# A change to a kernel

A Trainium2 kernel in Tile for eight cores. Each change is traced through the code before it is run; then its result is given, and at the end why.

## The inputs

From the reference program:

~~~python
kernel_name = 'mk_adaln_d1_jaxref_r8_f70f1d'
~~~

The reference program's inputs, by name, type and shape, before any split over the cores:

~~~text
L0_attn_q: bfloat16 [16, 256, 128]
L0_attn_Wq: bfloat16 [128, 128]
L0_attn_bq: bfloat16 [128]
L0_attn_Wk: bfloat16 [128, 128]
L0_attn_bk: bfloat16 [128]
L0_attn_Wv: bfloat16 [128, 128]
L0_attn_bv: bfloat16 [128]
L0_attn_Wo: bfloat16 [128, 128]
L0_attn_bo: bfloat16 [128]
L0_attn_rel_table: bfloat16 [129, 8]
L0_ffn_rw1: bfloat16 [128, 512]
L0_ffn_rb1: bfloat16 [512]
L0_ffn_rw2: bfloat16 [512, 8]
L0_ffn_rb2: bfloat16 [8]
L0_ffn_w1: bfloat16 [8, 128, 512]
L0_ffn_b1: bfloat16 [8, 512]
L0_ffn_w2: bfloat16 [8, 512, 128]
L0_ffn_b2: bfloat16 [8, 128]
L0_c: bfloat16 [16, 128]
L0_wmod: bfloat16 [128, 768]
~~~

## The kernel

This version passes the check below.

~~~python
import numpy as np
import ml_dtypes
import concourse.bass as bass
from concourse import mybir
AF = mybir.ActivationFunctionType
OP = mybir.AluOpType
F32 = mybir.dt.float32
BF = mybir.dt.bfloat16
CORES = ("core_a", "core_b", "hbm")
EPS = 1e-5
BOUND2 = 5625.0
def input_shard_spec():
    return {"L0_attn_q": (CORES, None, None), "L0_c": (CORES, None)}
def _consts():
    p = np.arange(128)
    ident = np.eye(128, dtype=np.float32)
    maskq = (p[:, None] // 8 == np.arange(16)[None, :]).astype(np.float32)
    maskb = np.repeat(maskq, 32, axis=1)
    expand = np.zeros((128, 16, 8, 4), np.float32)
    for h in range(16):
        for d in range(8):
            expand[h * 8 + d, h, d, :] = 1.0
    maskr = (3 - (p[:, None] % 4) == np.arange(4)[None, :]).astype(np.float32)
    allc = np.concatenate([ident, expand.reshape(128, 512), maskr, maskb], axis=1)
    return allc.astype(ml_dtypes.bfloat16)
def kernel(tc, ins, outs):
    nc = tc.nc
    x, c = ins["L0_attn_q"], ins["L0_c"]
    cb_np = _consts()
    NCB = cb_np.shape[1]
    cb_d = nc.inline_tensor(cb_np, name="const_bf")
    sync, act, pool, dve, pe = nc.sync, nc.scalar, nc.gpsimd, nc.vector, nc.tensor
    ISQ = float(1.0 / np.sqrt(8.0))
    with tc.sbuf_pool(name="sb", bufs=1) as sb, tc.sbuf_pool(name="wk", bufs=2) as wk, \
            tc.psum_pool(name="psS", bufs=3) as psS, tc.psum_pool(name="psM", bufs=2) as psM, \
            tc.tile_pool(name="dr", bufs=1, space=bass.MemoryType.DRAM) as dr, \
            tc.manual_schedule(engines={mybir.EngineType.PE, mybir.EngineType.DVE, mybir.EngineType.Activation}):
        def S_(name):
            return psS.tile([128, 1024], F32, name=name, tag="S")
        def M_(name, dt=F32, cols=512):
            return psM.tile([128, cols], dt, name=name, tag="M")
        named = {}
        def T_(name, shape, dt=F32):
            if name not in named:
                named[name] = sb.tile(shape, dt, name=name)
            return named[name]
        act.preload_act_table_set("natural_log_exp_and_others")
        xt = T_("xt", [128, 2, 2, 128], BF)
        sync.dma_start(out=xt[:], in_=x[:, :, :].rearrange("b (p t) e -> p b t e", t=2))
        cT_in = T_("cT_in", [128, 2], BF)
        bqkv = T_("bqkv", [128, 3], BF)
        relT = T_("relT", [8, 129], BF)
        cb = T_("cb", [128, NCB], BF)
        wmod = T_("wmod", [128, 768], BF)
        wq, wkk, wv, wo = (T_(n, [128, 128], BF) for n in ("wq", "wkk", "wv", "wo"))
        with nc.allow_non_contiguous_dma(reason="small transposed tables"):
            act.dma_start(out=cT_in[:], in_=c[:, :].rearrange("b e -> e b"))
            act.dma_start(out=relT[:], in_=ins["L0_attn_rel_table"][:, :].rearrange("r d -> d r"))
            sync.dma_start(out=wmod[:], in_=ins["L0_wmod"][:, :])
            act.dma_start(out=cb[:], in_=cb_d[:, :])
            sync.dma_start(out=wq[:], in_=ins["L0_attn_Wq"][:, :])
            sync.dma_start(out=wkk[:], in_=ins["L0_attn_Wk"][:, :])
            for i, n in enumerate(("bq", "bk", "bv")):
                sync.dma_start(out=bqkv[:, i:i + 1], in_=ins["L0_attn_" + n][:].rearrange("(e o) -> e o", o=1))
        sync.dma_start(out=wv[:], in_=ins["L0_attn_Wv"][:, :])
        sync.dma_start(out=wo[:], in_=ins["L0_attn_Wo"][:, :])
        rext = T_("rext", [8, 512], BF)
        pool.tensor_copy(rext[:, 191:320], relT[:, :])
        pool.tensor_copy(rext[:, 0:191], relT[:, 0:1].to_broadcast([8, 191]))
        pool.tensor_copy(rext[:, 320:512], relT[:, 128:129].to_broadcast([8, 192]))
        rext_d = dr.tile([8, 512], BF, name="rext_d")
        sync.dma_start(out=rext_d[:], in_=rext[:])
        MW = 496
        Mt = T_("Mt", [128, MW], BF)
        src = rext_d[:]
        for g in range(4):
            sk = bass.AP(tensor=src.tensor, offset=src.offset + 4 * (3 - g), ap=[[512, 8], [1, 4], [1, MW]])
            sync.dma_start(out=Mt[32 * g:32 * g + 32, :], in_=sk)
        bo_row = T_("bo_row", [1, 128], BF)
        sync.dma_start(out=bo_row[:], in_=ins["L0_attn_bo"][:].rearrange("(o e) -> o e", o=1))
        b1x = T_("b1x", [128, 9, 256], BF)
        for r in range(4):
            lo = 256 * (r % 2)
            sync.dma_start(out=b1x[32 * r:32 * r + 1, 0:8, :],
                           in_=ins["L0_ffn_b1"][:, lo:lo + 256].rearrange("(o k) f -> o k f", o=1))
            sync.dma_start(out=b1x[32 * r:32 * r + 1, 8, :],
                           in_=ins["L0_ffn_rb1"][lo:lo + 256].rearrange("(o f) -> o f", o=1))
        b2 = T_("b2", [8, 128], BF)
        sync.dma_start(out=b2[:], in_=ins["L0_ffn_b2"][:, :])
        rb2 = T_("rb2", [1, 8], BF)
        sync.dma_start(out=rb2[:], in_=ins["L0_ffn_rb2"][:].rearrange("(o e) -> o e", o=1))
        rw1 = T_("rw1", [128, 512], BF)
        sync.dma_start(out=rw1[:], in_=ins["L0_ffn_rw1"][:, :])
        rw2 = T_("rw2", [128, 4, 8], BF)
        sync.dma_start(out=rw2[:], in_=ins["L0_ffn_rw2"][:, :].rearrange("(c p) e -> p c e", p=128))
        w1 = T_("w1", [128, 8, 512], BF)
        w2 = T_("w2", [128, 8, 4, 128], BF)
        for e in range(0, 8, 2):
            sync.dma_start(out=w1[:, e:e + 2, :], in_=ins["L0_ffn_w1"][e:e + 2, :, :].rearrange("k e f -> e k f"))
            sync.dma_start(out=w2[:, e:e + 2], in_=ins["L0_ffn_w2"][e:e + 2, :, :].rearrange("k (c p) f -> p k c f", p=128))
        ident = cb[:, 0:128]
        expand = cb[:, 128:640].rearrange("p (h r) -> p h r", h=16)
        maskr = cb[:, 640:644]
        maskb = cb[:, 644:1156].rearrange("p (h n) -> p h n", h=16)
        epsT = T_("epsT", [128, 1])
        dve.memset(epsT[:], EPS)
        ones = T_("ones", [128, 512], BF)
        pool.memset(ones[:], 1.0)
        vA = T_("vA", [128, 4, 16, 9], BF)
        pool.memset(vA[:], 1.0)
        nhalf = T_("nhalf", [128, 2])
        pool.memset(nhalf[:], -0.5)
        def ln_stats(src, name):
            st, mv = T_(name + "_st", [128, 2, 6]), T_(name + "_mv", [128, 2, 2])
            for t in range(2):
                dve.bn_stats(st[:, t], src[:, t])
            for t in range(2):
                dve.bn_aggr(mv[:, t], st[:, t])
            return mv
        def ln_rstd(mv, name, on_pool):
            rs = T_(name + "_rs", [128, 2])
            if on_pool:
                dve.tensor_scalar(rs[:], mv[:, :, 1], EPS, None, op0=OP.add)
                pool.tensor_tensor(rs[:], rs[:], nhalf[:], op=OP.pow)
            else:
                act.activation(rs[:], mv[:, :, 1], AF.Ln, bias=epsT[:])
                act.activation(rs[:], rs[:], AF.Exp, scale=-0.5)
            return rs
        def ln_apply(out, src, mv, rs, t):
            dve.tensor_scalar(out[:, t], src[:, t], mv[:, t, 0:1], rs[:, t:t + 1], op0=OP.subtract, op1=OP.mult)
        def burn(out, n, lhsT, rhs, cols):
            for i in range(n):
                pe.matmul(out[:, 0:cols], lhsT=lhsT, rhs=rhs, start=True, stop=True)
        sp0 = S_("sp")
        burn(sp0, 3, xt[:, 0, 0], xt[:].rearrange("p b t e -> p (b t e)"), 512)
        pm = M_("pm")
        mv0 = ln_stats(xt[:, 0], "ln1_0")
        rs0 = ln_rstd(mv0, "ln1_0", False)
        mv1 = ln_stats(xt[:, 1], "ln1_1")
        sg = T_("sg", [128, 2])
        act.activation(sg[:], cT_in[:], AF.Exp, scale=-1.0)
        rs1 = ln_rstd(mv1, "ln1_1", False)
        nmr = T_("nmr", [128, 2])
        xn = [T_("xn%d" % b, [128, 2, 128], BF) for b in range(2)]
        ln_apply(xn[0], xt[:, 0], mv0, rs0, 0)
        dve.tensor_scalar(sg[:], sg[:], 1.0, None, op0=OP.add)
        dve.reciprocal(sg[:], sg[:])
        sc = T_("sc", [128, 2], BF)
        ln_apply(xn[0], xt[:, 0], mv0, rs0, 1)
        dve.tensor_tensor(sc[:], sg[:], cT_in[:], op=OP.mult)
        dve.tensor_tensor(nmr[:], mv1[:, :, 0], rs1[:], op=OP.mult)
        dve.tensor_scalar(nmr[:], nmr[:], -1.0, None, op0=OP.mult)
        for t in range(2):
            act.activation(xn[1][:, t], xt[:, 1, t], AF.Identity, bias=nmr[:, t:t + 1], scale=rs1[:, t:t + 1])
        scr = T_("scr", [128, 2, 128], BF)
        pool.tensor_copy(scr[:], sc[:].unsqueeze(2).to_broadcast([128, 2, 128]))
        bqF = T_("bqF", [128, 3])
        pool.tensor_copy(bqF[:], bqkv[:])
        bkc = T_("bkc", [128, 1])
        pool.tensor_scalar(bkc[:], bqF[:, 1:2], ISQ, None, op0=OP.mult)
        modc = T_("modc", [128, 4, 2])
        hT = T_("hT", [128, 512], BF)
        qT = T_("qT", [128, 4, 4, 32], BF)
        kT = T_("kT", [128, 512], BF)
        pTs, pqks = {}, {}
        prb = S_("prb")
        def norm_T(b):
            pTs[b] = prb[:, 512:768] if b else M_("pT")[:, 0:256]
            for t in range(2):
                pe.matmul(pTs[b].rearrange("e (p t) -> e t p", t=2)[:, t], lhsT=xn[b][:, t], rhs=ident,
                          start=True, stop=True)
        def norm_mod(b, split):
            hb, pT = hT[:, 256 * b:256 * b + 256], pTs[b]
            n = split
            act.activation(hb[:, n:256], pT[:, n:256], AF.Identity, bias=modc[:, 0, b:b + 1], scale=modc[:, 1, b:b + 1])
            if n:
                dve.tensor_scalar(hb[:, 0:n], pT[:, 0:n], modc[:, 1, b:b + 1], modc[:, 0, b:b + 1], op0=OP.mult, op1=OP.add)
        def proj_mm(b):
            hb = hT[:, 256 * b:256 * b + 256]
            pqks[b] = prb[:, 0:512] if b else M_("pqk")[:]
            pe.matmul(pqks[b][:, 0:256], lhsT=wq[:], rhs=hb, start=True, stop=True)
            pe.matmul(pqks[b][:, 256:512], lhsT=wkk[:], rhs=hb, start=True, stop=True)
        def q_evict(b, n_act):
            pqv = pqks[b][:, 0:256].rearrange("p (k a r c) -> p k r a c", k=2, a=8, r=4)
            for ah in range(2):
                o = qT[:, :, 2 * b + ah].rearrange("p r (a c) -> p r a c", c=4)
                if ah >= 2 - n_act:
                    act.activation(o, pqv[:, ah], AF.Identity, bias=bqF[:, 0:1])
                else:
                    dve.tensor_scalar(o, pqv[:, ah], bqF[:, 0:1], None, op0=OP.add)
        def k_evict(b):
            act.activation(kT[:, 256 * b:256 * b + 256], pqks[b][:, 256:512], AF.Identity, bias=bkc[:], scale=ISQ)
        qB = T_("qB", [128, 4, 4, 16, 32], BF)
        def mask_q(k, gp):
            dve.tensor_tensor(qB[:, k, 2 * gp:2 * gp + 2], qT[:, 2 * gp:2 * gp + 2, k].unsqueeze(2).to_broadcast([128, 2, 16, 32]),
                              maskb.unsqueeze(1).to_broadcast([128, 2, 16, 32]), op=OP.mult)
        identF = T_("identF", [128, 128])
        pool.tensor_copy(identF[:], ident)
        qRa = T_("qR", [128, 2, 16, 16, 4], BF)
        qR = [qRa[:, b] for b in range(2)]
        prs = {}
        def rel_mm(b, half):
            pr = prs[b, half] = M_("pr")
            for h in range(8):
                for g in range(4):
                    pe.matmul(pr[32 * g:32 * g + 32, h * 64:h * 64 + 64], lhsT=expand[:, 8 * half + h, :],
                              rhs=qT[:, g, 2 * b:2 * b + 2], start=True, stop=True, tile_position=(0, 32 * g))
        def rel_mask(b, half):
            dve.tensor_tensor(qR[b][:, 8 * half:8 * half + 8], prs[b, half][:].rearrange("p (h n c) -> p h n c", h=8, c=4),
                              maskr.unsqueeze(1).unsqueeze(1).to_broadcast([128, 8, 16, 4]), op=OP.mult)
        pvs = {}
        def val_mm(b):
            pvs[b] = prb[:, 768:1024] if b == 0 else M_("pvv")[:, 0:256]
            for i in range(2):
                pe.matmul(pvs[b][:, i * 128:(i + 1) * 128], lhsT=hT[:, b * 256 + i * 128:b * 256 + (i + 1) * 128],
                          rhs=wv[:], start=True, stop=True)
        def val_evict(b):
            o, i_ = vA[:, 2 * b:2 * b + 2, :, 0:8], pvs[b].rearrange("p (i h d) -> p i h d", i=2, h=16)
            if b == 0:
                act.activation(o, i_, AF.Copy)
            else:
                dve.tensor_copy(o, i_)
        for i, k in enumerate((0, 1, 3, 4)):
            pe.matmul(pm[:, 2 * i:2 * i + 2], lhsT=wmod[:, 128 * k:128 * k + 128], rhs=sc[:], start=True, stop=(i % 2 == 0))
            if i % 2:
                pe.matmul(pm[:, 2 * i:2 * i + 2], lhsT=ones[0:1, 0:128], rhs=ones[0:1, 0:2], start=False, stop=True)
        norm_T(0)
        dve.tensor_copy(modc[:], pm[:, 0:8].rearrange("p (k b) -> p k b", k=4))
        norm_mod(0, 128)
        pg = sp0[:, 0:512]
        for b in range(2):
            for i, k in enumerate((2, 5)):
                pe.matmul(pg[:, (i * 2 + b) * 128:(i * 2 + b + 1) * 128], lhsT=scr[:, b, :],
                          rhs=wmod[:, 128 * k:128 * k + 128], start=True, stop=True)
        gate = T_("gate", [128, 2, 2, 128])
        wog = T_("wog", [128, 2, 128], BF)
        bog = T_("bog", [1, 2, 128], BF)
        graw, hi, sel = T_("graw", [128, 512]), T_("g_hi", [128, 512]), T_("g_sel", [128, 512])
        gf = gate[:].rearrange("p a b e -> p (a b e)")
        proj_mm(0)
        norm_T(1)
        norm_mod(1, 0)
        q_evict(0, 1)
        k_evict(0)
        proj_mm(1)
        q_evict(1, 2)
        k_evict(1)
        act.activation(graw[:], pg, AF.Copy)
        pool.tensor_scalar(sel[:], graw[:], 0.0, None, op0=OP.is_ge)
        pool.tensor_scalar(hi[:], graw[:], 0.25, None, op0=OP.max)
        pool.tensor_scalar(graw[:], graw[:], -0.25, None, op0=OP.min)
        pool.tensor_tensor(hi[:], hi[:], graw[:], op=OP.subtract)
        pool.tensor_tensor(hi[:], hi[:], sel[:], op=OP.mult)
        pool.tensor_tensor(gf, hi[:], graw[:], op=OP.add)
        for b in range(2):
            pool.tensor_tensor(wog[:, b], wo[:], gate[:, 0, b], op=OP.mult)
            pool.tensor_tensor(bog[:, b], bo_row[:], gate[0:1, 0, b], op=OP.mult)
        mask_q(0, 0)
        rel_mm(0, 0)
        rel_mm(0, 1)
        rel_mask(0, 0)
        rel_mask(0, 1)
        val_mm(0)
        val_evict(0)
        cT = T_("cT", [128, 512], BF)
        eTs = {}
        sps = {}
        def unit_qk(k, jh, gp, warm, first=True):
            b = k // 2
            if first and jh == 0 and gp == 0:
                eTs[k] = wk.tile([128, 2, 16, 4, 32], BF, name="eT")
            sp = sps[k, jh, gp] = sp0 if first and (k, jh, gp) == (0, 0, 0) else S_("sp")
            burn(sp, warm, ident, ones[:], 512)
            for j in range(2):
                pe.matmul(sp[:, 512 * j:512 * j + 512], lhsT=kT[:, b * 256 + jh * 128:b * 256 + jh * 128 + 128],
                          rhs=qB[:, k, gp * 2 + j].rearrange("p h n -> p (h n)"), start=True, stop=False)
        def unit_rel(k, jh, gp):
            b, ah = k // 2, k % 2
            rel_scores(sps[k, jh, gp], gp, Mt, jh * 128 - 128 * ah + 240, qR[b][:, :, 8 * ah:8 * ah + 8, :])
        def rel_scores(sp, gp, M, t_hi, q):
            for a in range(8):
                for j in range(2):
                    g = gp * 2 + j
                    ov = sp[:, 512 * j:512 * j + 512].rearrange("p (h a c) -> p h a c", h=16, a=8)
                    pe.matmul(ov[:, :, a, :], lhsT=M[32 * g:32 * g + 32, t_hi - 16 * a:t_hi - 16 * a + 128],
                              rhs=q[32 * g:32 * g + 32, :, a, :], start=False, stop=(a == 7), tile_position=(32 * g, 0))
        def scores(sp, gp, kt, qb, M, t_hi, q):
            for j in range(2):
                pe.matmul(sp[:, 512 * j:512 * j + 512], lhsT=kt, rhs=qb[:, gp * 2 + j].rearrange("p h n -> p (h n)"),
                          start=True, stop=False)
            rel_scores(sp, gp, M, t_hi, q)
        def unit_exp(k, jh, gp):
            act.activation(eTs[k][:, jh, :, 2 * gp:2 * gp + 2, :].rearrange("p h g n -> p g h n"),
                           sps[k, jh, gp][:].rearrange("p (g h n) -> p g h n", g=2, h=16), AF.Exp)
        cns = {}
        def context(eT, v, key):
            pc = M_("pc")
            for h in range(16):
                for jh in range(2):
                    pe.matmul(pc[:, 9 * h:9 * h + 9], lhsT=eT[:, jh, h].rearrange("p g n -> p (g n)"),
                              rhs=v[:, jh, h, :], start=(jh == 0), stop=(jh == 1))
            pcv = pc[:, 0:144].rearrange("p (h k) -> p h k", k=9)
            rc = wk.tile([128, 16], F32, name="rc")
            dve.reciprocal(rc[:], pcv[:, :, 8])
            cn = cns[key] = wk.tile([128, 16, 8], BF, name="cn")
            dve.tensor_tensor(cn[:], pcv[:, :, 0:8], rc[:].unsqueeze(2).to_broadcast([128, 16, 8]), op=OP.mult)
        def context_T(cn, out):
            pct = M_("pct", BF, 1024)
            pe.transpose(pct[:, 0:128], cn[:].rearrange("p h d -> p (h d)"), ident)
            dve.tensor_scalar(out.rearrange("p (a r c) -> p r a c", a=8, r=4),
                              pct[:, 0:128].rearrange("p (r a c) -> p r a c", r=4, a=8), bqF[:, 2:3], None, op0=OP.add)
        def ctx_a(k):
            context(eTs[k], vA[:, 2 * (k // 2):2 * (k // 2) + 2], k)
        def ctx_b(k):
            context_T(cns[k], cT[:, k * 128:k * 128 + 128])
        x1 = T_("x1", [128, 4, 128])
        h2 = T_("h2", [128, 512], BF)
        pas, x2s, mrs = {}, {}, {}
        def mid_a(b):
            pa = M_("pa")
            for t in range(2):
                o = pa[:, t * 128:(t + 1) * 128]
                pe.matmul(o, lhsT=cT[:, 256 * b:256 * b + 256].rearrange("p (n t) -> p t n", t=2)[:, t],
                          rhs=wog[:, b], start=True, stop=False)
                pe.matmul(o, lhsT=ones[0:1, 0:128], rhs=bog[:, b], start=False, stop=True)
            x1b = x1[:, 2 * b:2 * b + 2]
            dve.tensor_tensor(x1b, pa[:, 0:256].rearrange("p (t e) -> p t e", t=2), xt[:, b], op=OP.add)
            mv = ln_stats(x1b, "ln2_%d" % b)
            mrs[b] = mv, ln_rstd(mv, "ln2_%d" % b, True)
        def mid_b(b):
            mv, rs = mrs[b]
            x2s[b] = T_("x2_%d" % b, [128, 2, 128], BF)
            for t in range(2):
                ln_apply(x2s[b], x1[:, 2 * b:2 * b + 2], mv, rs, t)
        def mid_c(b):
            pT2 = M_("pT2", BF, 1024)
            for t in range(2):
                pe.transpose(pT2[:, t * 128:(t + 1) * 128], x2s[b][:, t], ident)
            dve.tensor_scalar(h2[:, 256 * b:256 * b + 256], pT2[:, 0:256],
                              modc[:, 3, b:b + 1], modc[:, 2, b:b + 1], op0=OP.mult, op1=OP.add)
        heads = T_("heads", [128, 16], BF)
        sq = [T_("sq%d" % i, [128, 512], BF) for i in range(2)]
        sqr = T_("sqr", [8, 129], BF)
        mx2 = T_("mx2", [16, 3])
        fl = T_("fl", [16, 1], BF)
        flag_i = T_("flag_i", [1, 1], mybir.dt.int32)
        def bound_sq():
            pool.tensor_copy(heads[:], maskb[:, :, 0])
            pool.tensor_tensor(sqr[:], relT[:], relT[:], op=OP.mult)
            pool.tensor_tensor(sq[0][:], qT[:].rearrange("p r k n -> p (r k n)"), qT[:].rearrange("p r k n -> p (r k n)"), op=OP.mult)
            pool.tensor_tensor(sq[1][:], kT[:], kT[:], op=OP.mult)
        def bound_max(i):
            pn = M_("pn")
            n = 129 if i == 2 else 512
            pe.matmul(pn[0:16, 0:n], lhsT=ones[0:8, 0:16] if i == 2 else heads[:], rhs=sqr[:] if i == 2 else sq[i][:], start=True, stop=True)
            dve.tensor_reduce(mx2[:, i:i + 1], pn[0:16, 0:n], axis=mybir.AxisListType.X, op=OP.max)
        def bound_flag():
            dve.tensor_tensor(mx2[:, 1:2], mx2[:, 1:2], mx2[:, 2:3], op=OP.add)
            dve.tensor_tensor(mx2[:, 0:1], mx2[:, 0:1], mx2[:, 1:2], op=OP.mult)
            dve.tensor_scalar(fl[:], mx2[:, 0:1], BOUND2 / 2, None, op0=OP.is_le)
        def bound_sum():
            pn = M_("pn")
            pe.matmul(pn[0:1, 0:1], lhsT=fl[:], rhs=ones[0:16, 0:1], start=True, stop=True)
            dve.tensor_copy(flag_i[:], pn[0:1, 0:1])
        def guarded():
            eTg = T_("eTg", [128, 2, 16, 4, 32], BF)
            sT = T_("sTg", [128, 2, 2048])
            qBs, kTs = T_("qBs", [128, 4, 16, 32], BF), T_("kTs", [128, 128], BF)
            qRs, Mts = T_("qRs", [128, 16, 8, 4], BF), T_("Mts", [128, 240], BF)
            vAs, nm = T_("vAs", [128, 2, 16, 9], BF), T_("nmg", [128, 1])
            eN, eB = T_("eNg", [128, 256], BF), T_("eBg", [128, 2, 16, 128], BF)
            with tc.For_i(0, 2) as b, tc.For_i(0, 2) as ah:
                dve.tensor_copy(qBs[:], qB[:].rearrange("p (b a) g h n -> p b a g h n", b=2)[:, bass.ds(b, 1), bass.ds(ah, 1)]
                                .rearrange("p b a g h n -> p (b a g) h n"))
                dve.tensor_copy(qRs[:], qRa[:].rearrange("p b h (a n) c -> p b a h n c", a=2)[:, bass.ds(b, 1), bass.ds(ah, 1)]
                                .rearrange("p b a h n c -> p (b a h) n c"))
                dve.tensor_copy(vAs[:], vA[:, bass.ds(b * 2, 2)])
                with tc.For_i(0, 2) as jh:
                    dve.tensor_copy(kTs[:], kT[:, bass.ds(b * 256 + jh * 128, 128)])
                    dve.tensor_copy(Mts[:], Mt[:, bass.ds(jh * 128 - ah * 128 + 128, 240)])
                    for gp in range(2):
                        sp = S_("sp")
                        scores(sp, gp, kTs[:], qBs, Mts, 112, qRs)
                        dve.tensor_copy(sT[:, bass.ds(jh, 1), 1024 * gp:1024 * gp + 1024].rearrange("p o n -> p (o n)"), sp[:])
                with tc.For_i(0, 16) as ch:
                    ps = M_("ps")
                    stg = T_("stg", [128, 2, 128])
                    dve.tensor_copy(stg[:], sT[:, :, bass.ds(ch * 128, 128)])
                    for j in range(2):
                        pe.transpose(ps[:, j * 128:j * 128 + 128], stg[:, j], identF[:])
                    dve.tensor_reduce(nm[:], ps[:, 0:256], axis=mybir.AxisListType.X, op=OP.max)
                    dve.tensor_scalar(nm[:], nm[:], -1.0, None, op0=OP.mult)
                    act.activation(eN[:], ps[:, 0:256], AF.Exp, bias=nm[:])
                    pb = M_("pb", BF, 1024)
                    for j in range(2):
                        pe.transpose(pb[:, j * 128:j * 128 + 128], eN[:, j * 128:j * 128 + 128], ident)
                    dve.tensor_copy(eB[:, :, bass.ds(ch, 1)].rearrange("p j o n -> p j (o n)"),
                                    pb[:, 0:256].rearrange("p (j n) -> p j n", j=2))
                for j in range(2):
                    dve.tensor_copy(eTg[:, j].rearrange("p h g n -> p g h n"), eB[:, j].rearrange("p (g q) (h n) -> p g (q h) n", g=4, n=32))
                context(eTg, vAs, "g")
                context_T(cns["g"], cT[:, bass.ds(b * 256 + ah * 128, 128)])
        behind = [
            lambda: mask_q(0, 1),
            lambda: (mask_q(1, 0), mask_q(1, 1)),
            lambda: (rel_mm(1, 0), rel_mask(1, 0)),
            lambda: (rel_mm(1, 1), rel_mask(1, 1)),
            lambda: (val_mm(1), mask_q(2, 0)),
            lambda: (val_evict(1), ctx_a(0)),
            lambda: (ctx_b(0), mask_q(2, 1), bound_sq()),
            lambda: mask_q(3, 0),
            lambda: (bound_max(2), bound_max(0)),
            lambda: (ctx_a(1), mask_q(3, 1)),
            lambda: ctx_b(1),
            lambda: (mid_a(0), bound_max(1), bound_flag()),
            lambda: bound_sum(),
            lambda: (ctx_a(2), mid_b(0)),
            lambda: (ctx_b(2), mid_c(0)),
            lambda: None,
        ]
        units = [(k, jh, gp) for k in range(4) for gp in range(2) for jh in range(2)]
        unit_qk(*units[0], 0)
        for u in range(16):
            if u + 1 < 16:
                unit_qk(*units[u + 1], 1 if u == 0 else 0)
            unit_rel(*units[u])
            unit_exp(*units[u])
            behind[u]()
        ENG = mybir.EngineType
        n_ok = nc.values_load(flag_i[0:1, 0:1], engines=(ENG.PE, ENG.DVE, ENG.Activation, ENG.Pool, ENG.SP), min_val=0, max_val=16)
        ctx_a(3)
        ctx_b(3)
        with tc.If(n_ok < 16, preferred_fallthrough_block=False):
            guarded()
            mid_a(0)
            mid_b(0)
            mid_c(0)
        def hidden_bias(pair):
            phs = [S_("ph") for _ in pair]
            for c in range(2):
                for i, (e, b) in enumerate(pair):
                    for half in range(2):
                        r = 32 * (2 * i + half)
                        cc = 2 * half + c
                        pe.matmul(phs[i][:, 256 * cc:256 * cc + 256], lhsT=b1x[r:r + 1, e, 128 * c:128 * c + 128],
                                  rhs=ones[r:r + 1, 0:256], start=(c == 0), stop=False, tile_position=(r, 0))
            return phs
        def hidden(ph, e, b):
            sh = wk.tile([128, 4, 256], BF, name="sh", tag="sh", bufs=4)
            wsrc = rw1[:] if e == 8 else w1[:, e]
            for cc in range(4):
                pe.matmul(ph[:, 256 * cc:256 * cc + 256], lhsT=wsrc[:, 128 * cc:128 * cc + 128],
                          rhs=h2[:, 256 * b:256 * b + 256], start=False, stop=(cc % 2 == 1))
            act.activation(sh[:].rearrange("p c n -> p (c n)"), ph[:], AF.Silu)
            return sh
        we = T_("we", [128, 4, 8])
        acc = T_("acc", [128, 4, 128])
        rst = {}
        def router_a(sr, b):
            pl = M_("pl")
            for t in range(2):
                for cc in range(4):
                    pe.matmul(pl[:, 8 * t:8 * t + 8], lhsT=sr[:, cc, 128 * t:128 * t + 128], rhs=rw2[:, cc, :],
                              start=(cc == 0), stop=False)
                pe.matmul(pl[:, 8 * t:8 * t + 8], lhsT=ones[0:1, 0:128], rhs=rb2[:], start=False, stop=True)
            nm = "_%d" % b
            lg, mx = T_("lg" + nm, [128, 2, 8]), T_("mx" + nm, [128, 2, 8])
            dve.tensor_copy(lg[:].rearrange("p t e -> p (t e)"), pl[:, 0:16])
            for t in range(2):
                dve.max(mx[:, t], lg[:, t])
            dd, w_b = T_("dd" + nm, [128, 2, 1]), T_("w_b" + nm, [128, 2, 8])
            web_ = we[:, 2 * b:2 * b + 2]
            dve.tensor_tensor(dd[:], mx[:, :, 1:2], mx[:, :, 0:1], op=OP.subtract)
            dve.tensor_tensor(web_, lg[:], mx[:, :, 0:1].to_broadcast([128, 2, 8]), op=OP.is_ge)
            dve.tensor_tensor(w_b[:], lg[:], mx[:, :, 1:2].to_broadcast([128, 2, 8]), op=OP.is_ge)
            dve.tensor_tensor(w_b[:], w_b[:], web_, op=OP.subtract)
            rst[b] = dd, w_b
        def router_b(b):
            nm = "_%d" % b
            dd, w_b = rst[b]
            p1, p2 = T_("p1" + nm, [128, 2, 1]), T_("p2" + nm, [128, 2, 1])
            web_ = we[:, 2 * b:2 * b + 2]
            act.activation(p2[:], dd[:], AF.Tanh, scale=0.5)
            dve.tensor_scalar(p1[:], p2[:], -0.5, 0.5, op0=OP.mult, op1=OP.add)
            dve.tensor_scalar(p2[:], p2[:], 0.5, 0.5, op0=OP.mult, op1=OP.add)
            dve.tensor_tensor(web_, web_, p1[:].to_broadcast([128, 2, 8]), op=OP.mult)
            dve.tensor_tensor(w_b[:], w_b[:], p2[:].to_broadcast([128, 2, 8]), op=OP.mult)
            dve.tensor_tensor(web_, web_, w_b[:], op=OP.add)
            web = rst[b] = T_("web" + nm, [128, 2, 8], BF)
            dve.tensor_copy(web[:], web_)
        def router_c(b):
            pw = M_("pw", BF, 1024)
            for t in range(2):
                pe.transpose(pw[0:8, 128 * t:128 * t + 128], rst[b][:, t], ident)
            weT = rst[b] = T_("weT_%d" % b, [8, 256], BF)
            dve.tensor_copy(weT[:], pw[0:8, 0:256])
        def router_d(b):
            pB = M_("pB")
            for t in range(2):
                pe.matmul(pB[:, 128 * t:128 * t + 128], lhsT=rst[b][:, 128 * t:128 * t + 128], rhs=b2[:], start=True, stop=True)
            ab = acc[:, 2 * b:2 * b + 2]
            dve.tensor_tensor(ab, ab, pB[:, 0:256].rearrange("p (t e) -> p t e", t=2), op=OP.add)
        mine = [T_("mine%d" % b, [128, 2, 128], BF) for b in range(2)]
        def second(sh, e, b):
            py = M_("py")
            for t in range(2):
                for cc in range(4):
                    pe.matmul(py[:, 128 * t:128 * t + 128], lhsT=sh[:, cc, 128 * t:128 * t + 128],
                              rhs=w2[:, e, cc], start=(cc == 0), stop=(cc == 3))
            ab = acc[:, 2 * b:2 * b + 2]
            for t in range(2):
                T = 2 * b + t
                p_, w_ = py[:, 128 * t:128 * t + 128], we[:, T, e:e + 1]
                if e == 0:
                    dve.tensor_scalar(acc[:, T], p_, w_, None, op0=OP.mult)
                elif e < 5:
                    dve.scalar_tensor_tensor(acc[:, T], p_, w_, acc[:, T], op0=OP.mult, op1=OP.add)
                else:
                    last = wk.tile([128, 128], F32, name="last")
                    dve.scalar_tensor_tensor(last[:], p_, w_, gate[:, 1, b], op0=OP.mult, op1=OP.mult)
                    dve.tensor_tensor(mine[b][:, t] if e == 7 else acc[:, T], last[:], acc[:, T], op=OP.add)
            if e == 4:
                dve.tensor_tensor(ab, ab, gate[:, 1, b].unsqueeze(1).to_broadcast([128, 2, 128]), op=OP.mult)
                dve.tensor_tensor(ab, ab, x1[:, 2 * b:2 * b + 2], op=OP.add)
        def gather(b):
            every = T_("every%d" % b, [128, 8, 256], BF)
            with tc.collective(replica_groups=[list(range(8))], shared_outs=[every[:]], sems=1) as cc_:
                (recv,) = cc_.sems
                inc = cc_.remote_dma_broadcast_einops(every[:], mine[b][:].rearrange("p t e -> p (t e)"), remote_sem=recv,
                                                      repeat="R p f -> S p R f")
                cc_.wait_inc(recv, inc, acquire=[every[:]])
            sync.dma_start(out=outs[0][:, :, :].rearrange("(r b) (p t) e -> b p r (t e)", b=2, t=2)[b], in_=every[:])
        items = [(8, 0)] + [(e, 0) for e in range(8)] + [(8, 1)] + [(e, 1) for e in range(8)]
        shs = {}
        extra = {
            0: lambda: mid_a(1),
            2: lambda: router_a(shs[0], 0),
            3: lambda: router_b(0),
            5: lambda: mid_b(1),
            6: lambda: (mid_c(1), router_c(0)),
            7: lambda: router_d(0),
            11: lambda: router_a(shs[9], 1),
            12: lambda: router_b(1),
            15: lambda: router_c(1),
            16: lambda: router_d(1),
        }
        for s_ in range(20):
            if s_ < 18:
                if s_ % 2 == 0:
                    phs = hidden_bias(items[s_:s_ + 2])
                shs[s_] = hidden(phs[s_ % 2], *items[s_])
            if s_ in extra:
                extra[s_]()
            if s_ >= 2 and items[s_ - 2][0] < 8:
                second(shs[s_ - 2], *items[s_ - 2])
                if items[s_ - 2] == (7, 0):
                    gather(0)
        gather(1)
~~~

## The check

Each version is built for the chip and then run in the instruction-level simulator with its race detector on. The run must end, and the outputs must be finite and agree with the reference within bounds. A version can fail by a data race, a semaphore race, a deadlock, NaN or inf, wrong values, a read of memory that it has not written, or a refusal by the build. The simulator fills memory that was never written with NaN and refuses most reads of bytes that still belong to an earlier tile. Tile gives a tile its slot at its first write; tiles of one tag take their slots in the order in which the code first writes them, while other ready work may be reordered; a deadlock over slots is found when the kernel is built.

## Change 1, to the kernel above

~~~diff
--- before.py
+++ after.py
@@ -15,13 +15,13 @@
     p = np.arange(128)
     ident = np.eye(128, dtype=np.float32)
     maskq = (p[:, None] // 8 == np.arange(16)[None, :]).astype(np.float32)
-    maskb = np.repeat(maskq, 32, axis=1)
+    maskh = np.repeat(maskq[:, 0:8] + maskq[:, 8:16], 32, axis=1)
     expand = np.zeros((128, 16, 8, 4), np.float32)
     for h in range(16):
         for d in range(8):
             expand[h * 8 + d, h, d, :] = 1.0
     maskr = (3 - (p[:, None] % 4) == np.arange(4)[None, :]).astype(np.float32)
-    allc = np.concatenate([ident, expand.reshape(128, 512), maskr, maskb], axis=1)
+    allc = np.concatenate([ident, expand.reshape(128, 512), maskr, maskh, maskq], axis=1)
     return allc.astype(ml_dtypes.bfloat16)
 def kernel(tc, ins, outs):
     nc = tc.nc
@@ -29,6 +29,7 @@
     cb_np = _consts()
     NCB = cb_np.shape[1]
     cb_d = nc.inline_tensor(cb_np, name="const_bf")
+    blk_d = nc.inline_tensor(np.repeat(np.eye(2, dtype=np.float32), 256, axis=1).astype(ml_dtypes.bfloat16), name="const_blk")
     sync, act, pool, dve, pe = nc.sync, nc.scalar, nc.gpsimd, nc.vector, nc.tensor
     ISQ = float(1.0 / np.sqrt(8.0))
     with tc.sbuf_pool(name="sb", bufs=1) as sb, tc.sbuf_pool(name="wk", bufs=2) as wk, \
@@ -78,13 +79,15 @@
             sync.dma_start(out=Mt[32 * g:32 * g + 32, :], in_=sk)
         bo_row = T_("bo_row", [1, 128], BF)
         sync.dma_start(out=bo_row[:], in_=ins["L0_attn_bo"][:].rearrange("(o e) -> o e", o=1))
-        b1x = T_("b1x", [128, 9, 256], BF)
+        b1x = T_("b1x", [128, 9, 128], BF)
+        blk = T_("blk", [128, 512], BF)
         for r in range(4):
             lo = 256 * (r % 2)
-            sync.dma_start(out=b1x[32 * r:32 * r + 1, 0:8, :],
-                           in_=ins["L0_ffn_b1"][:, lo:lo + 256].rearrange("(o k) f -> o k f", o=1))
-            sync.dma_start(out=b1x[32 * r:32 * r + 1, 8, :],
-                           in_=ins["L0_ffn_rb1"][lo:lo + 256].rearrange("(o f) -> o f", o=1))
+            sync.dma_start(out=blk[32 * r:32 * r + 2, :], in_=blk_d[:, :])
+            sync.dma_start(out=b1x[32 * r:32 * r + 2, 0:8, :],
+                           in_=ins["L0_ffn_b1"][:, lo:lo + 256].rearrange("k (c f) -> c k f", c=2))
+            sync.dma_start(out=b1x[32 * r:32 * r + 2, 8, :],
+                           in_=ins["L0_ffn_rb1"][lo:lo + 256].rearrange("(c f) -> c f", c=2))
         b2 = T_("b2", [8, 128], BF)
         sync.dma_start(out=b2[:], in_=ins["L0_ffn_b2"][:, :])
         rb2 = T_("rb2", [1, 8], BF)
@@ -101,7 +104,8 @@
         ident = cb[:, 0:128]
         expand = cb[:, 128:640].rearrange("p (h r) -> p h r", h=16)
         maskr = cb[:, 640:644]
-        maskb = cb[:, 644:1156].rearrange("p (h n) -> p h n", h=16)
+        maskh = cb[:, 644:900].rearrange("p (h n) -> p h n", h=8)
+        heads = cb[:, 900:916]
         epsT = T_("epsT", [128, 1])
         dve.memset(epsT[:], EPS)
         ones = T_("ones", [128, 512], BF)
@@ -131,7 +135,7 @@
         def burn(out, n, lhsT, rhs, cols):
             for i in range(n):
                 pe.matmul(out[:, 0:cols], lhsT=lhsT, rhs=rhs, start=True, stop=True)
-        sp0 = S_("sp")
+        prb, pgS, sp0 = S_("prb"), S_("pgS"), S_("sp")
         burn(sp0, 3, xt[:, 0, 0], xt[:].rearrange("p b t e -> p (b t e)"), 512)
         pm = M_("pm")
         mv0 = ln_stats(xt[:, 0], "ln1_0")
@@ -163,7 +167,6 @@
         qT = T_("qT", [128, 4, 4, 32], BF)
         kT = T_("kT", [128, 512], BF)
         pTs, pqks = {}, {}
-        prb = S_("prb")
         def norm_T(b):
             pTs[b] = prb[:, 512:768] if b else M_("pT")[:, 0:256]
             for t in range(2):
@@ -190,10 +193,10 @@
                     dve.tensor_scalar(o, pqv[:, ah], bqF[:, 0:1], None, op0=OP.add)
         def k_evict(b):
             act.activation(kT[:, 256 * b:256 * b + 256], pqks[b][:, 256:512], AF.Identity, bias=bkc[:], scale=ISQ)
-        qB = T_("qB", [128, 4, 4, 16, 32], BF)
+        qB = T_("qB", [128, 4, 4, 8, 32], BF)
         def mask_q(k, gp):
-            dve.tensor_tensor(qB[:, k, 2 * gp:2 * gp + 2], qT[:, 2 * gp:2 * gp + 2, k].unsqueeze(2).to_broadcast([128, 2, 16, 32]),
-                              maskb.unsqueeze(1).to_broadcast([128, 2, 16, 32]), op=OP.mult)
+            dve.tensor_tensor(qB[:, k, 2 * gp:2 * gp + 2], qT[:, 2 * gp:2 * gp + 2, k].unsqueeze(2).to_broadcast([128, 2, 8, 32]),
+                              maskh.unsqueeze(1).to_broadcast([128, 2, 8, 32]), op=OP.mult)
         identF = T_("identF", [128, 128])
         pool.tensor_copy(identF[:], ident)
         qRa = T_("qR", [128, 2, 16, 16, 4], BF)
@@ -227,7 +230,7 @@
         norm_T(0)
         dve.tensor_copy(modc[:], pm[:, 0:8].rearrange("p (k b) -> p k b", k=4))
         norm_mod(0, 128)
-        pg = sp0[:, 0:512]
+        pg = pgS[:, 0:512]
         for b in range(2):
             for i, k in enumerate((2, 5)):
                 pe.matmul(pg[:, (i * 2 + b) * 128:(i * 2 + b + 1) * 128], lhsT=scr[:, b, :],
@@ -238,13 +241,20 @@
         graw, hi, sel = T_("graw", [128, 512]), T_("g_hi", [128, 512]), T_("g_sel", [128, 512])
         gf = gate[:].rearrange("p a b e -> p (a b e)")
         proj_mm(0)
-        norm_T(1)
-        norm_mod(1, 0)
         q_evict(0, 1)
         k_evict(0)
+        mask_q(0, 0)
+        norm_T(1)
+        rel_mm(0, 0)
+        rel_mm(0, 1)
+        rel_mask(0, 0)
+        rel_mask(0, 1)
+        norm_mod(1, 0)
         proj_mm(1)
         q_evict(1, 2)
         k_evict(1)
+        val_mm(0)
+        val_evict(0)
         act.activation(graw[:], pg, AF.Copy)
         pool.tensor_scalar(sel[:], graw[:], 0.0, None, op0=OP.is_ge)
         pool.tensor_scalar(hi[:], graw[:], 0.25, None, op0=OP.max)
@@ -255,25 +265,23 @@
         for b in range(2):
             pool.tensor_tensor(wog[:, b], wo[:], gate[:, 0, b], op=OP.mult)
             pool.tensor_tensor(bog[:, b], bo_row[:], gate[0:1, 0, b], op=OP.mult)
-        mask_q(0, 0)
-        rel_mm(0, 0)
-        rel_mm(0, 1)
-        rel_mask(0, 0)
-        rel_mask(0, 1)
-        val_mm(0)
-        val_evict(0)
         cT = T_("cT", [128, 512], BF)
         eTs = {}
         sps = {}
-        def unit_qk(k, jh, gp, warm, first=True):
+        def unit_qk(k, jh, gp, warm):
             b = k // 2
-            if first and jh == 0 and gp == 0:
+            if jh == 0 and gp == 0:
                 eTs[k] = wk.tile([128, 2, 16, 4, 32], BF, name="eT")
-            sp = sps[k, jh, gp] = sp0 if first and (k, jh, gp) == (0, 0, 0) else S_("sp")
-            burn(sp, warm, ident, ones[:], 512)
-            for j in range(2):
-                pe.matmul(sp[:, 512 * j:512 * j + 512], lhsT=kT[:, b * 256 + jh * 128:b * 256 + jh * 128 + 128],
-                          rhs=qB[:, k, gp * 2 + j].rearrange("p h n -> p (h n)"), start=True, stop=False)
+            sp = sps[k, jh, gp] = sp0 if (k, jh, gp) == (0, 0, 0) else S_("sp")
+            burn(sp, 1, ident, ones[:, 0:warm], warm)
+            qk_scores(sp, gp, kT[:, b * 256 + jh * 128:b * 256 + jh * 128 + 128], qB[:, k])
+        def qk_scores(sp, gp, kt, qb):
+            for first in (True, False):
+                for j in range(2):
+                    T = (j + gp + (not first)) % 2
+                    pe.matmul(sp[:, 512 * j + 256 * T:512 * j + 256 * T + 256], lhsT=kt[64 * T:64 * T + 64],
+                              rhs=qb[64 * T:64 * T + 64, gp * 2 + j].rearrange("p h n -> p (h n)"),
+                              start=first, stop=False, tile_position=(64 * T, 0))
         def unit_rel(k, jh, gp):
             b, ah = k // 2, k % 2
             rel_scores(sps[k, jh, gp], gp, Mt, jh * 128 - 128 * ah + 240, qR[b][:, :, 8 * ah:8 * ah + 8, :])
@@ -285,9 +293,7 @@
                     pe.matmul(ov[:, :, a, :], lhsT=M[32 * g:32 * g + 32, t_hi - 16 * a:t_hi - 16 * a + 128],
                               rhs=q[32 * g:32 * g + 32, :, a, :], start=False, stop=(a == 7), tile_position=(32 * g, 0))
         def scores(sp, gp, kt, qb, M, t_hi, q):
-            for j in range(2):
-                pe.matmul(sp[:, 512 * j:512 * j + 512], lhsT=kt, rhs=qb[:, gp * 2 + j].rearrange("p h n -> p (h n)"),
-                          start=True, stop=False)
+            qk_scores(sp, gp, kt, qb)
             rel_scores(sp, gp, M, t_hi, q)
         def unit_exp(k, jh, gp):
             act.activation(eTs[k][:, jh, :, 2 * gp:2 * gp + 2, :].rearrange("p h g n -> p g h n"),
@@ -338,21 +344,19 @@
                 pe.transpose(pT2[:, t * 128:(t + 1) * 128], x2s[b][:, t], ident)
             dve.tensor_scalar(h2[:, 256 * b:256 * b + 256], pT2[:, 0:256],
                               modc[:, 3, b:b + 1], modc[:, 2, b:b + 1], op0=OP.mult, op1=OP.add)
-        heads = T_("heads", [128, 16], BF)
         sq = [T_("sq%d" % i, [128, 512], BF) for i in range(2)]
         sqr = T_("sqr", [8, 129], BF)
         mx2 = T_("mx2", [16, 3])
         fl = T_("fl", [16, 1], BF)
         flag_i = T_("flag_i", [1, 1], mybir.dt.int32)
         def bound_sq():
-            pool.tensor_copy(heads[:], maskb[:, :, 0])
             pool.tensor_tensor(sqr[:], relT[:], relT[:], op=OP.mult)
             pool.tensor_tensor(sq[0][:], qT[:].rearrange("p r k n -> p (r k n)"), qT[:].rearrange("p r k n -> p (r k n)"), op=OP.mult)
             pool.tensor_tensor(sq[1][:], kT[:], kT[:], op=OP.mult)
         def bound_max(i):
             pn = M_("pn")
             n = 129 if i == 2 else 512
-            pe.matmul(pn[0:16, 0:n], lhsT=ones[0:8, 0:16] if i == 2 else heads[:], rhs=sqr[:] if i == 2 else sq[i][:], start=True, stop=True)
+            pe.matmul(pn[0:16, 0:n], lhsT=ones[0:8, 0:16] if i == 2 else heads, rhs=sqr[:] if i == 2 else sq[i][:], start=True, stop=True)
             dve.tensor_reduce(mx2[:, i:i + 1], pn[0:16, 0:n], axis=mybir.AxisListType.X, op=OP.max)
         def bound_flag():
             dve.tensor_tensor(mx2[:, 1:2], mx2[:, 1:2], mx2[:, 2:3], op=OP.add)
@@ -365,10 +369,11 @@
         def guarded():
             eTg = T_("eTg", [128, 2, 16, 4, 32], BF)
             sT = T_("sTg", [128, 2, 2048])
-            qBs, kTs = T_("qBs", [128, 4, 16, 32], BF), T_("kTs", [128, 128], BF)
+            qBs, kTs = T_("qBs", [128, 4, 8, 32], BF), T_("kTs", [128, 128], BF)
             qRs, Mts = T_("qRs", [128, 16, 8, 4], BF), T_("Mts", [128, 240], BF)
             vAs, nm = T_("vAs", [128, 2, 16, 9], BF), T_("nmg", [128, 1])
             eN, eB = T_("eNg", [128, 256], BF), T_("eBg", [128, 2, 16, 128], BF)
+            sp = S_("sp")
             with tc.For_i(0, 2) as b, tc.For_i(0, 2) as ah:
                 dve.tensor_copy(qBs[:], qB[:].rearrange("p (b a) g h n -> p b a g h n", b=2)[:, bass.ds(b, 1), bass.ds(ah, 1)]
                                 .rearrange("p b a g h n -> p (b a g) h n"))
@@ -379,7 +384,6 @@
                     dve.tensor_copy(kTs[:], kT[:, bass.ds(b * 256 + jh * 128, 128)])
                     dve.tensor_copy(Mts[:], Mt[:, bass.ds(jh * 128 - ah * 128 + 128, 240)])
                     for gp in range(2):
-                        sp = S_("sp")
                         scores(sp, gp, kTs[:], qBs, Mts, 112, qRs)
                         dve.tensor_copy(sT[:, bass.ds(jh, 1), 1024 * gp:1024 * gp + 1024].rearrange("p o n -> p (o n)"), sp[:])
                 with tc.For_i(0, 16) as ch:
@@ -408,49 +412,37 @@
             lambda: (val_mm(1), mask_q(2, 0)),
             lambda: (val_evict(1), ctx_a(0)),
             lambda: (ctx_b(0), mask_q(2, 1), bound_sq()),
-            lambda: mask_q(3, 0),
+            lambda: (mask_q(3, 0), mask_q(3, 1)),
             lambda: (bound_max(2), bound_max(0)),
-            lambda: (ctx_a(1), mask_q(3, 1)),
-            lambda: ctx_b(1),
-            lambda: (mid_a(0), bound_max(1), bound_flag()),
-            lambda: bound_sum(),
-            lambda: (ctx_a(2), mid_b(0)),
+            lambda: ctx_a(1),
+            lambda: (ctx_b(1), bound_max(1)),
+            lambda: (mid_a(0), bound_flag()),
+            lambda: None,
+            lambda: (ctx_a(2), bound_sum(), mid_b(0)),
             lambda: (ctx_b(2), mid_c(0)),
             lambda: None,
         ]
         units = [(k, jh, gp) for k in range(4) for gp in range(2) for jh in range(2)]
-        unit_qk(*units[0], 0)
+        unit_qk(*units[0], 512)
         for u in range(16):
             if u + 1 < 16:
-                unit_qk(*units[u + 1], 1 if u == 0 else 0)
+                unit_qk(*units[u + 1], 512 if u < 2 else 256)
             unit_rel(*units[u])
             unit_exp(*units[u])
             behind[u]()
-        ENG = mybir.EngineType
-        n_ok = nc.values_load(flag_i[0:1, 0:1], engines=(ENG.PE, ENG.DVE, ENG.Activation, ENG.Pool, ENG.SP), min_val=0, max_val=16)
-        ctx_a(3)
-        ctx_b(3)
-        with tc.If(n_ok < 16, preferred_fallthrough_block=False):
-            guarded()
-            mid_a(0)
-            mid_b(0)
-            mid_c(0)
-        def hidden_bias(pair):
-            phs = [S_("ph") for _ in pair]
-            for c in range(2):
-                for i, (e, b) in enumerate(pair):
-                    for half in range(2):
-                        r = 32 * (2 * i + half)
-                        cc = 2 * half + c
-                        pe.matmul(phs[i][:, 256 * cc:256 * cc + 256], lhsT=b1x[r:r + 1, e, 128 * c:128 * c + 128],
-                                  rhs=ones[r:r + 1, 0:256], start=(c == 0), stop=False, tile_position=(r, 0))
-            return phs
-        def hidden(ph, e, b):
-            sh = wk.tile([128, 4, 256], BF, name="sh", tag="sh", bufs=4)
+        def hidden_bias(phs, pair):
+            for i, (e, b) in enumerate(pair):
+                for half in range(2):
+                    r = 32 * (2 * i + half)
+                    pe.matmul(phs[i][:, 512 * half:512 * half + 512], lhsT=b1x[r:r + 2, e, :], rhs=blk[r:r + 2, :],
+                              start=True, stop=False, tile_position=(r, 0))
+        def hidden_mm(ph, e, b):
             wsrc = rw1[:] if e == 8 else w1[:, e]
             for cc in range(4):
                 pe.matmul(ph[:, 256 * cc:256 * cc + 256], lhsT=wsrc[:, 128 * cc:128 * cc + 128],
                           rhs=h2[:, 256 * b:256 * b + 256], start=False, stop=(cc % 2 == 1))
+        def hidden_act(ph):
+            sh = wk.tile([128, 4, 256], BF, name="sh", tag="sh", bufs=4)
             act.activation(sh[:].rearrange("p c n -> p (c n)"), ph[:], AF.Silu)
             return sh
         we = T_("we", [128, 4, 8])
@@ -531,13 +523,29 @@
                 cc_.wait_inc(recv, inc, acquire=[every[:]])
             sync.dma_start(out=outs[0][:, :, :].rearrange("(r b) (p t) e -> b p r (t e)", b=2, t=2)[b], in_=every[:])
         items = [(8, 0)] + [(e, 0) for e in range(8)] + [(8, 1)] + [(e, 1) for e in range(8)]
+        phs = [S_("ph"), S_("ph")]
+        def first_pair():
+            hidden_bias(phs, items[0:2])
+            for j in range(2):
+                hidden_mm(phs[j], *items[j])
+        first_pair()
+        ENG = mybir.EngineType
+        n_ok = nc.values_load(flag_i[0:1, 0:1], engines=(ENG.PE, ENG.DVE, ENG.Activation, ENG.Pool, ENG.SP), min_val=0, max_val=16)
+        ctx_a(3)
+        ctx_b(3)
+        with tc.If(n_ok < 16, preferred_fallthrough_block=False):
+            guarded()
+            mid_a(0)
+            mid_b(0)
+            mid_c(0)
+            first_pair()
         shs = {}
         extra = {
             0: lambda: mid_a(1),
-            2: lambda: router_a(shs[0], 0),
+            2: lambda: (router_a(shs[0], 0), mid_b(1)),
             3: lambda: router_b(0),
-            5: lambda: mid_b(1),
-            6: lambda: (mid_c(1), router_c(0)),
+            4: lambda: mid_c(1),
+            6: lambda: router_c(0),
             7: lambda: router_d(0),
             11: lambda: router_a(shs[9], 1),
             12: lambda: router_b(1),
@@ -546,9 +554,12 @@
         }
         for s_ in range(20):
             if s_ < 18:
-                if s_ % 2 == 0:
-                    phs = hidden_bias(items[s_:s_ + 2])
-                shs[s_] = hidden(phs[s_ % 2], *items[s_])
+                if s_ % 2 == 0 and s_:
+                    phs = [S_("ph"), S_("ph")]
+                    hidden_bias(phs, items[s_:s_ + 2])
+                if s_ > 1:
+                    hidden_mm(phs[s_ % 2], *items[s_])
+                shs[s_] = hidden_act(phs[s_ % 2])
             if s_ in extra:
                 extra[s_]()
             if s_ >= 2 and items[s_ - 2][0] < 8:
~~~

### Trace

1. Hunks in order.
 - `_consts`: `maskb` (512 columns) becomes `maskh` (256) plus `maskq` (16).
 - New DRAM constant `blk_d`, [2,512].
 - `b1x` shrinks to [128,9,128]; `blk` [128,512] is new; both load two rows per quadrant.
 - `maskh` and `heads` become slices of `cb`.
 - `prb, pgS, sp0` are three tiles of tag "S"; `pg` moves from `sp0` to `pgS`.
 - `qB` and `qBs` halve to 8 head columns; `mask_q` follows.
 - The prologue is reordered: masks and rel work move ahead of `norm_mod(1, 0)`.
 - `unit_qk` always burns once; `qk_scores` uses 64-row tiles.
 - `heads` and its Pool copy are removed.
 - `guarded` takes one `sp` outside its loops.
 - `behind` is reshuffled.
 - `hidden_bias`, `hidden_mm` and `hidden_act` replace `hidden`; `first_pair` runs before the If and again inside it.
 - `extra` moves `mid_b(1)` and `mid_c(1)` earlier.

2. Do the constant offsets agree? The widths 128+512+4+256+16 give 916. `maskr` is 640:644, `maskh` 644:900 (8×32) and `heads` 900:916, which is `maskq`, one column per head. The old `heads` was column 0 of each repeated mask, so the values are the same. It is now a bare AP, and `bound_max` uses `heads` without `[:]`.

3. Does the folded mask still separate heads? Column h' of `maskh` is 1 where p//8 is h' or h'+8. With rows 0–63 alone only heads 0–7 remain; with rows 64–127 only heads 8–15. `qk_scores` writes columns `512 * j + 256 * T`: T=0 gives heads 0–7 times 32, and T=1 gives heads 8–15. That is the old (h n) layout, and the dropped rows held zeros in the old product. Shapes: lhsT [64,128], rhs [64,256], out [128,256]. Both operands start at partition 64T, matching `tile_position=(64 * T, 0)`.

4. Do the accumulate bits hold in a bank holding two halves? For gp=0 the issue order is (bank 0, T0, start), (bank 1, T1, start), (bank 0, T1), (bank 1, T0). The Trainium skill's PSUM page says a first matmul clears the bits of the whole 2 KiB bank on the quadrants it writes, and a later one overwrites where the bit is clear. M=128 covers all quadrants. The burn's bits in bank 0 are therefore cleared by the first qk matmul, and the second half overwrites instead of adding. The rel matmuls then add on set bits. For gp=1 T starts at 1 for j=0, and the same reasoning applies.

5. Can two row tiles write one bank at once? Rows 0–63 and 64–127 are independent, and the PSUM page warns that such writes collide.
 - Take gp=0. Matmuls 1 (bank 0, T0) and 2 (bank 1, T1) may overlap, on different banks. Matmul 3 (bank 0, T1) uses matmul 2's rows, so it follows matmul 2; matmul 1 completed before matmul 2, since the TensorE page says matmuls start and end in program order. Matmul 4 (bank 1, T0) starts after 3, hence after 2.
 - Next comes rel. In the main loop `unit_qk` of u+1, with a 128-row `burn`, lies between qk(u) and rel(u), so all row groups are occupied in between. For u=15 there is rel(14) and all of `behind[14]` in between, including 128-row matmuls.
 - In `guarded`, rel follows directly. For gp=0, g=0 (rows 0–31) into bank 0 follows matmul 4 on rows 0–63; matmul 3 ended before 4. For gp=1 the last qk is (bank 1, T1), and g=2 (row 64) shares its rows. The `(j + gp + (not first)) % 2` term gives that order.

6. `hidden_bias`: do the four row tiles share a bank? r=0,32,64,96 go to `phs[0]` banks 0 and 1, then `phs[1]` banks 0 and 1: four distinct banks. Value: the sum over c' of b1[lo+128c'+f] times `blk[c', col]` gives b1[lo+128c+f] in columns 256c. With lo=256·half this matches chunk cc=2·half+c. The load uses `lo = 256 * (r % 2)` and r=2i+half, so half agrees. All 512 columns get their bits, and `hidden_mm` adds with start=False. Only rows 32r and 32r+1 of `blk` and `b1x` are read, and the DMAs write exactly those.

7. S slots: three slots, two banks each, plus two M banks make eight. First writes are `sp0` (burn), `pgS`, `prb` (`norm_T(1)`), then unit 1's tile. Unit 1 needs a slot from `pgS` (after `graw`) or `prb` (after `val_evict(0)`); both readers precede the units on ACT and depend on nothing in them. Middle trip: unit 8's tile waits for unit 5's exp, long issued. End: the two `ph` tiles take the slots of units 13 and 14, and `guarded`'s `sp` takes unit 15's. A tile per gp would have contended with held `phs`; the single `S_("sp")` fits. At s_=2 the new pair waits for `hidden_act` of 0, earlier on ACT.

8. M slots in the prologue: pm, pT, pqk, pr, pr. The second pr needs pqk evicted by `q_evict(0, 1)` and `k_evict(0)`, both ahead of `norm_mod(1, 0)` on ACT. `rel_mask(0, 0)` on DVE follows `mask_q(0, 0)`, needing only `qT` from b=0. PE's `proj_mm(1)` waits on ACT's `norm_mod(1, 0)`, which waits on `norm_T(1)`, earlier on PE. No cycle appears.

9. Are the reshuffled producers early enough? `mask_q(0, 1)` runs at u=0, used by unit 2 at u=1. `mask_q(3, ·)` runs at u=7, used at u=11. `mask_q(2, 1)` runs at u=6, used at u=9. `eT` for k=3 is first written at u=12, after `ctx_a(1)` at u=9 freed its slot. `bound_max(1)` at 10 precedes `bound_flag` at 11, `bound_sum` at 13, then the load. `mid_a(0)` at 11 follows `ctx_b(1)` at 10.

10. `first_pair` reads `h2[:, 0:256]`, written by `mid_c(0)` at u=14. If the If is taken, `mid_c(0)` rewrites h2 and `first_pair` restarts both banks with start=True, so stale sums vanish. The later `hidden_act` reads either result. Is the closure's `phs` the right pair? Rebinding happens only at s_=2, after both calls.

11. `extra`: `mid_a(1)` at 0 sets `mrs[1]`, `mid_b(1)` at 2 and `mid_c(1)` at 4 follow, and h2 for b=1 is first read at s_=10. SBUF: `qB` drops 8 KiB per partition and `blk` adds 1 KiB, so space falls.

12. Weighing: no fault was met. The riskiest access is two 64-row tiles sharing a PSUM bank; it is closed by `T = (j + gp + (not first)) % 2` together with in-order matmul completion. A stricter rule for row tiles in one bank would be the remaining danger. The forecast is a pass.

Verdict before the run: it passes the check (chance of passing: 85 in 100).

### Result

The version failed with a data race.

~~~text
concourse.bass_interp.WorkerRaceCondition: Worker process crashed during simulation: 1 (exit code 1), 2 (exit code 1), 3 (exit code 1), 4 (exit code 1), 5 (exit code 1), 6 (exit code 1), 7 (exit code 1), 8 (exit code 1)
Worker 1 raised bass_rust.PsumBankConflict: PSUM bank conflict (core 0): PE WRITE(sp_188) and the earlier PE WRITE(sp_188) both use PSUM bank 0, partitions 0-31, and nothing orders them: the earlier instruction is PE instruction #178 and engine PE is only synchronized with PE instructions through #170. PSUM collision: two Tensor Engine matmuls from different row tiles (stationary operands at SBUF partitions 0 and 64, tiling mode 64x128) write the same PSUM bank quadrant (partitions 0-127 and 0-127) without ordering. The PE array runs different row tiles of one tiling mode concurrently; on trn2 [cut]
Prior Instruction I-370 :  PE Matmult wait:S[DVE_88]>=20 out=[dt.float32@sp_188_set:[[1024, 128], [1, 256]]] in=[dt.bfloat16@qB_236_set:[[4096, 64], [1, 256]], dt.bfloat16@kT_235_set:[[512, 64], [1, 128]]] start_tensor_calc=True stop_tensor_calc=False tile_size=(64, 128) tile_position=(0, 0) ldweights=False  layer=timed_kernel
Current Instruction I-372 :  PE Matmult out=[dt.float32@sp_188_set+256:[[1024, 128], [1, 256]]] in=[dt.bfloat16@qB_236_set+262144:[[4096, 64], [1, 256]], dt.bfloat16@kT_235_set+32768:[[512, 64], [1, 128]]] start_tensor_calc=False stop_tensor_calc=False tile_size=(64, 128) tile_position=(64, 0) ldweights=False  layer=timed_kernel
Prior Instruction Traceback:
File "kernel.py", line 426, in kernel
unit_qk(*units[0], 512)
File "kernel.py", line 277, in unit_qk
qk_scores(sp, gp, kT[:, b * 256 + jh * 128:b * 256 + jh * 128 + 128], qB[:, k])
File "kernel.py", line 282, in qk_scores
pe.matmul(sp[:, 512 * j + 256 * T:512 * j + 256 * T + 256], lh
~~~

## Trying a fix

Both writes are `qk_scores` matmuls of the first unit. I-370, PE #178, has T=0 and writes `sp` columns 0-255; I-372 has T=1 and writes 256-511, the same bank. Their row tiles differ in mode 64x128, and PE is synchronized only through #170. Two pairs were issued: (bank 0, T0), (bank 1, T1), then (bank 0, T1), (bank 1, T0). Queue order is no wait, so step 5's chain through the middle matmul does not count. The message is cut after "on trn2". The change's slices `kt[64 * T:64 * T + 64]` and `qb[64 * T:64 * T + 64, ...]`, two row tiles in each bank, set it off, for `guarded` too. In each bank only one 64-row tile may write. Swapping the layout would make the rel tiles clash, so the second halves must use the whole array, with zeroed rows in a padded `kT`.

~~~diff
--- before.py
+++ after.py
@@ -167,4 +167,7 @@
         qT = T_("qT", [128, 4, 4, 32], BF)
         kT = T_("kT", [128, 512], BF)
+        kZ = T_("kZ", [128, 2, 512], BF)
+        pool.memset(kZ[64:128, 0, :], 0.0)
+        pool.memset(kZ[0:64, 1, :], 0.0)
         pTs, pqks = {}, {}
         def norm_T(b):
@@ -194,4 +197,6 @@
         def k_evict(b):
             act.activation(kT[:, 256 * b:256 * b + 256], pqks[b][:, 256:512], AF.Identity, bias=bkc[:], scale=ISQ)
+            for T in range(2):
+                dve.tensor_copy(kZ[64 * T:64 * T + 64, T, 256 * b:256 * b + 256], kT[64 * T:64 * T + 64, 256 * b:256 * b + 256])
         qB = T_("qB", [128, 4, 4, 8, 32], BF)
         def mask_q(k, gp):
@@ -275,12 +280,13 @@
             sp = sps[k, jh, gp] = sp0 if (k, jh, gp) == (0, 0, 0) else S_("sp")
             burn(sp, 1, ident, ones[:, 0:warm], warm)
-            qk_scores(sp, gp, kT[:, b * 256 + jh * 128:b * 256 + jh * 128 + 128], qB[:, k])
+            qk_scores(sp, gp, kZ[:, :, b * 256 + jh * 128:b * 256 + jh * 128 + 128], qB[:, k])
         def qk_scores(sp, gp, kt, qb):
             for first in (True, False):
                 for j in range(2):
                     T = (j + gp + (not first)) % 2
-                    pe.matmul(sp[:, 512 * j + 256 * T:512 * j + 256 * T + 256], lhsT=kt[64 * T:64 * T + 64],
-                              rhs=qb[64 * T:64 * T + 64, gp * 2 + j].rearrange("p h n -> p (h n)"),
-                              start=first, stop=False, tile_position=(64 * T, 0))
+                    lo, hi_ = (64 * T, 64 * T + 64) if first else (0, 128)
+                    pe.matmul(sp[:, 512 * j + 256 * T:512 * j + 256 * T + 256], lhsT=kt[lo:hi_, T],
+                              rhs=qb[lo:hi_, gp * 2 + j].rearrange("p h n -> p (h n)"),
+                              start=first, stop=False, tile_position=(lo, 0))
         def unit_rel(k, jh, gp):
             b, ah = k // 2, k % 2
@@ -370,5 +376,5 @@
             eTg = T_("eTg", [128, 2, 16, 4, 32], BF)
             sT = T_("sTg", [128, 2, 2048])
-            qBs, kTs = T_("qBs", [128, 4, 8, 32], BF), T_("kTs", [128, 128], BF)
+            qBs, kTs = T_("qBs", [128, 4, 8, 32], BF), T_("kTs", [128, 2, 128], BF)
             qRs, Mts = T_("qRs", [128, 16, 8, 4], BF), T_("Mts", [128, 240], BF)
             vAs, nm = T_("vAs", [128, 2, 16, 9], BF), T_("nmg", [128, 1])
@@ -382,5 +388,5 @@
                 dve.tensor_copy(vAs[:], vA[:, bass.ds(b * 2, 2)])
                 with tc.For_i(0, 2) as jh:
-                    dve.tensor_copy(kTs[:], kT[:, bass.ds(b * 256 + jh * 128, 128)])
+                    dve.tensor_copy(kTs[:], kZ[:, :, bass.ds(b * 256 + jh * 128, 128)])
                     dve.tensor_copy(Mts[:], Mt[:, bass.ds(jh * 128 - ah * 128 + 128, 240)])
                     for gp in range(2):
~~~

Each bank now gets one 64-row tile, then a 128-row matmul whose zeroed key rows drop the other heads, then one 32-row tile; no two row tiles of one mode share it. The first half clears the bank's bits, so the second still overwrites. `kZ` adds 2 KiB per partition, less than `qB` gave back, and its DVE copies wait only on ACT's earlier eviction. The remaining risk is the direct step from 64-row to 128-row mode, or a later fault hidden so far. A pass is likely. Chance of passing: 79 in 100.

The patched version passed the check.

The run confirms that the unordered pair is gone; the patched version was not run on a chip. This cures the fault: a bank gets one 64-row tile, and the second half fills all rows. It gives up the row-tile overlap of the second halves. "only one 64-row tile may write" and "must use the whole array" are too strong: two 64-row tiles with a real wait between the halves would also do. Whether the run entered the patched `guarded` is not shown.

## Why change 1 failed

The Trainium skill's PSUM page leaves it to software to synchronize different row tiles in one bank; issue order does not. Different columns do not help, because the unit is the bank and quadrant, and both outputs cover all four quadrants of the bank. Before the change, one full-height matmul per bank, with zeros from `maskb`, protected these lines. The page measured such collisions on trn2 as error 1004 at four or more columns; whether this interleaving overlaps on the chip is not run.

The trace in hindsight. Step 5 found the right place and closed it wrongly. It says "matmul 1 completed before matmul 2, since the TensorE page says matmuls start and end in program order", and, of matmul 4, that it "starts after 3, hence after 2".

In-order completion says only that matmul 1 finishes before matmul 2 finishes. It does not say that matmul 1 has finished when matmul 3 starts: the same page has one matmul's drain overlapping the next one's fill. Matmul 4 shares no rows with 2 or 3, so the argument is weaker still there.

The same step's closing of rel in `guarded` leans on the same in-order reading and was not established; in the patched version a 128-row matmul stands before rel in each bank. Step 12 named the shared bank as the riskiest access, then accepted it. Step 11 also miscounts, without effect on the result: `items[9]` is `(8, 1)`, so h2 for b=1 is first read at s_=9, not s_=10, still after `mid_c(1)` at 4. Step 10 says that rebinding of `phs` happens only at s_=2; it first happens there and again at each later even s_ below 18, which leaves its conclusion standing.

To carry over. When a matmul is split into row tiles, list the PSUM bank of each tile: two different row tiles of one mode in one bank and quadrant need a real ordering, which in-order start and completion of matmuls does not give.
